# A change to a kernel

A Trainium2 kernel in raw Bass for eight cores. Each change is traced through the code before it is run; then its result is given, and at the end why.

## The inputs

The reference program's inputs, by name, type and shape, before any split over the cores:

~~~text
L0_attn_x: float32 [8, 2048, 1024]
L0_attn_fwd_a_logit: float32 [1024]
L0_attn_fwd_Wx: float32 [1024, 1024]
L0_attn_fwd_bx: float32 [1024]
L0_attn_fwd_Wgx: float32 [1024, 1024]
L0_attn_fwd_bgx: float32 [1024]
L0_attn_fwd_Wga: float32 [1024, 1024]
L0_attn_fwd_bga: float32 [1024]
L0_attn_fwd_Wo: float32 [1024, 1024]
L0_attn_fwd_bo: float32 [1024]
L0_attn_bwd_a_logit: float32 [1024]
L0_attn_bwd_Wx: float32 [1024, 1024]
L0_attn_bwd_bx: float32 [1024]
L0_attn_bwd_Wgx: float32 [1024, 1024]
L0_attn_bwd_bgx: float32 [1024]
L0_attn_bwd_Wga: float32 [1024, 1024]
L0_attn_bwd_bga: float32 [1024]
L0_attn_bwd_Wo: float32 [1024, 1024]
L0_attn_bwd_bo: float32 [1024]
L0_attn_ld_W: float32 [1024, 1024]
L0_attn_ld_b: float32 [1024]
L0_ffn_weights: float32 [1024, 1024]
L0_ffn_scale: float32 [1024]
L0_ffn_bias: float32 [1024]
~~~

## The kernel

This version passes the check below.

~~~python
import numpy as np
import concourse.bass as bass
import concourse.mybir as mybir
from concourse.bass_utils import run_bass_kernel_spmd
F32 = mybir.dt.float32
BF16 = mybir.dt.bfloat16
AF = mybir.ActivationFunctionType
ALU = mybir.AluOpType
D = 1024
S = 2048
B = 8
CH = 8
NT = 4
EPS = 1e-5
VEC_NAMES = ["af", "ab", "bxf", "bxb", "bgxf", "bgxb", "bgaf", "bgab",
             "bof", "bob"]
VCOL = {n: i * 8 for i, n in enumerate(VEC_NAMES)}
W_NAMES = ["Wxf", "Wxb", "Wgxf", "Wgxb", "Wgaf", "Wgab", "Wof", "Wob", "Wld", "Wffn"]
PLAN = [("L", t) for t in range(4)]
for q in range(1, 4):
    for g in range(4):
        PLAN += [("W", q, 2 * g), ("W", q, 2 * g + 1), ("F", 4 * q - 4 + g)]
    PLAN += [("L", 4 * q + t) for t in range(4)]
LAST = list(range(12, 16))
PLAN += [("F", t) for t in LAST]
FIN = {t: t - 4 for t in range(4, 16)}
def build_program():
    nc = bass.Bass("TRN2", target_bir_lowering=False)
    x_hbm = nc.dram_tensor("x", [128, 4 * 4096], F32, kind="ExternalInput")
    xt_hbm = nc.dram_tensor("xt", [S, D], F32, kind="ExternalInput")
    rows_hbm = nc.dram_tensor("rows", [3, D], F32, kind="ExternalInput")
    w_hbm = {}
    for wn in W_NAMES:
        w_hbm[wn] = nc.dram_tensor(wn, [128, CH * D], F32, kind="ExternalInput")
    vecs_hbm = nc.dram_tensor("vecs", [128, 8 * len(VEC_NAMES)], F32, kind="ExternalInput")
    out_hbm = nc.dram_tensor("out", [S, D], F32, kind="ExternalOutput")
    A1 = nc.alloc_sbuf_tensor("A1", [128, 16384], BF16)
    A2 = nc.alloc_sbuf_tensor("A2", [128, 16384], BF16)
    A3 = nc.alloc_sbuf_tensor("A3", [128, 16384], BF16)
    A4 = nc.alloc_sbuf_tensor("A4", [128, 16384], BF16)
    A5 = nc.alloc_sbuf_tensor("A5", [128, 16384], BF16)
    SL = nc.alloc_sbuf_tensor("SL", [128, 4096], BF16)
    WO = nc.alloc_sbuf_tensor("WO", [128, 16384], BF16)
    ldb_sb = nc.alloc_sbuf_tensor("ldb_sb", [128, 1024], F32)
    wt_sb = nc.alloc_sbuf_tensor("wt_sb", [128, 512], F32)
    stat_sb = nc.alloc_sbuf_tensor("stat_sb", [128, 2 * 16 * 5], F32)
    vecs_sb = nc.alloc_sbuf_tensor("vecs_sb", [128, 8 * len(VEC_NAMES)], F32)
    dvec_sb = nc.alloc_sbuf_tensor("dvec_sb", [128, 48], F32)
    ps = nc.alloc_psum_tensor("ps", [128, 4096], F32)
    def f32v(arena, byte_off, n):
        return arena.ap()[:, byte_off // 2: byte_off // 2 + 2 * n].bitcast(F32)
    def vcol(nm, o):
        return vecs_sb[:, VCOL[nm] + o: VCOL[nm] + o + 1]
    def bank(b, n=1):
        return ps.ap()[:, b * 512:(b + n) * 512]
    def wtile(base_ap, o, k):
        return base_ap[:, o * 1024 + k * 128: o * 1024 + (k + 1) * 128]
    def slab(wn, o):
        return w_hbm[wn].ap()[:, o * 1024:(o + 1) * 1024]
    def pair(ap2):
        return ap2.rearrange("p (c t) -> p c t", c=2)
    eps_ap = dvec_sb[:, 40:41]
    xp_ap = [f32v(A5, 4096 * i, 1024) for i in range(8)]
    xg3 = A1.ap().rearrange("p (k t) -> p k t", k=CH)
    gx_ap = [f32v(A4, 0, 2048), f32v(A5, 0, 2048)]
    ga_ap = [f32v(A4, 8192, 2048), f32v(A5, 8192, 2048)]
    ab_ap = [f32v(A4, 16384, 2048), f32v(A5, 16384, 2048)]
    slab_ap = [SL.ap()[:, i * 1024:(i + 1) * 1024] for i in range(4)]
    wof, wob = WO.ap()[:, 0:8192], WO.ap()[:, 8192:16384]
    wld = A3.ap()[:, 0:8192]
    def rowslab(base, k):
        return base[:, k * 1024:(k + 1) * 1024]
    def wsg(k):
        return (A4 if k < 4 else A5).ap()[:, 12288 + (k % 4) * 1024: 12288 + (k % 4 + 1) * 1024]
    def xf(i):
        return f32v(SL, (i % 2) * 4096, 1024) if i in (2, 3) else f32v(A4, (i % 2) * 4096, 1024)
    def g2(k):
        return A5.ap()[:, k * 512:(k + 1) * 512]
    def xr(t):
        return f32v(A4, 8192 + (t % 4) * 4096, 1024)
    def x1(t):
        base = A5.ap()[:, 4096:8192] if t < 12 else A2.ap()[:, 0:4096]
        return base[:, (t % 4) * 1024:(t % 4 + 1) * 1024]
    def x1t(q):
        base = A5.ap()[:, 8192:12288] if q < 3 else A2.ap()[:, 4096:8192]
        return base.rearrange("p (k t) -> p k t", k=CH)
    def ff(t):
        if t >= 12:
            return f32v(A1, (t - 12) * 4096, 1024)
        return f32v(SL, (t % 4) * 4096, 1024) if t % 4 < 2 else f32v(A3, 8192 + (t % 4) * 4096, 1024)
    fsc_row, fbi_row = f32v(A3, 24576, 1024), f32v(A3, 28672, 1024)
    def stat(norm, t, j):
        c = (norm * 16 + t) * 5 + j
        return stat_sb[:, c:c + 1]
    def tokens(hbm, t):
        return hbm.ap()[t * 128:(t + 1) * 128, :]
    TILES = [it for it in PLAN if it[0] != "W"]
    def tile_pair(it):
        return bank(4 + 2 * (TILES.index(it) % 2), 2)
    sem = nc.alloc_semaphore
    d_vecs = sem("d_vecs")
    d_xp = [sem(f"d_xp{i}") for i in range(8)]
    d_xp0b = sem("d_xp0b")
    d_wx = [sem(f"d_wx{i}") for i in range(16)]
    d_slab = [sem(f"d_slab{i}") for i in range(4)]
    d_wo = [sem(f"d_wo{i}") for i in range(16)]
    d_wld = [sem(f"d_wld{i}") for i in range(8)]
    d_wt = sem("d_wt")
    d_xf = [sem(f"d_xf{i}") for i in range(4)]
    d_xr = [sem(f"d_xr{i}") for i in range(4)]
    d_rows = [sem(f"d_rows{i}") for i in range(3)]
    d_x1t = [sem(f"d_x1t{i}") for i in range(4)]
    d_out = [sem(f"d_out{i}") for i in range(4)]
    d_last = [sem(f"d_last{i}") for i in range(len(LAST))]
    s_const = sem("s_const")
    s_ae = sem("s_ae")
    s_dvec = sem("s_dvec")
    s_warm = sem("s_warm")
    s_gelu = sem("s_gelu")
    s_p2 = sem("s_p2")
    s_xb = sem("s_xb")
    s_gx = sem("s_gx")
    s_ga = sem("s_ga")
    s_sig = sem("s_sig")
    s_a = sem("s_a")
    s_asq = sem("s_asq")
    s_t = sem("s_t")
    s_gxx = sem("s_gxx")
    s_xin = sem("s_xin")
    s_scan = sem("s_scan")
    s_sgn = sem("s_sgn")
    s_rows = sem("s_rows")
    s_wo = sem("s_wo")
    s_u = sem("s_u")
    s_g2 = sem("s_g2")
    s_xx = sem("s_xx")
    s_ld = sem("s_ld")
    s_r1 = sem("s_r1")
    s_sq1 = sem("s_sq1")
    s_m1 = sem("s_m1")
    s_var1 = sem("s_var1")
    s_ln1 = sem("s_ln1")
    s_rstd1 = sem("s_rstd1")
    s_x1 = sem("s_x1")
    s_ff = sem("s_ff")
    s_fs = sem("s_fs")
    s_fb = sem("s_fb")
    s_rl = sem("s_rl")
    s_r2 = sem("s_r2")
    s_sq2 = sem("s_sq2")
    s_m2 = sem("s_m2")
    s_var2 = sem("s_var2")
    s_ln2 = sem("s_ln2")
    s_rstd2 = sem("s_rstd2")
    s_nm2 = sem("s_nm2")
    s_o = sem("s_o")
    def store(e, t):
        e.wait_ge(s_o, t + 1)
        e.dma_start(tokens(out_hbm, t), ff(t)).then_inc(d_last[t - LAST[0]] if t in LAST else d_out[t % 4], 16)
    def load_xf(e, i):
        if i in (2, 3):
            e.wait_ge(s_gx, 16)
            e.wait_ge(s_ga, 16)
        if i >= 4:
            e.wait_ge(s_u, 2 * i - 6 if i < 6 else 2 * i - 2)
        e.dma_start(xf(i), x_hbm.ap()[:, i * 1024:(i + 1) * 1024]).then_inc(d_xf[i if i < 4 else i % 2], 16)
    def load_xr(e, t):
        e.dma_start(xr(t), tokens(xt_hbm, t)).then_inc(d_xr[t % 4], 16)
    def sync_program(e):
        x0 = x_hbm.ap()[:, 0:1024]
        e.dma_start(xp_ap[0][:, 0:512], x0[:, 0:512]).then_inc(d_xp[0], 16)
        e.dma_start(xp_ap[0][:, 512:1024], x0[:, 512:1024]).then_inc(d_xp0b, 16)
        for j in range(1, 16):
            if j == 4:
                e.wait_ge(d_wx[5], 16)
            if j >= 8:
                e.wait_ge(s_gelu, j - 6)
            e.dma_start(xp_ap[j % 8], x_hbm.ap()[:, j * 1024:(j + 1) * 1024]).then_inc(d_xp[j % 8], 16)
        e.dma_start(ldb_sb[:], row(0)).then_inc(d_rows[0], 16)
        for n in range(16):
            if n > 0:
                e.wait_ge(s_sgn, n)
            e.dma_start(wt_sb[:], w_hbm["Wffn"].ap()[:, n * 512:(n + 1) * 512]).then_inc(d_wt, 16)
        e.wait_ge(s_scan, 15)
        for i in range(4):
            load_xf(e, i)
        load_xr(e, 0)
        e.wait_ge(d_wld[4], 16)
        for t in range(1, 4):
            load_xr(e, t)
        load_xf(e, 4)
        load_xf(e, 5)
        e.wait_ge(s_gxx, 16)
        e.dma_start(fsc_row, row(1)).then_inc(d_rows[1], 16)
        e.dma_start(fbi_row, row(2)).then_inc(d_rows[2], 16)
        for t in range(16):
            e.wait_ge(s_x1, t + 1)
            if 4 <= t < 12:
                e.wait_ge(s_ff, t - 3)
            if t >= 12:
                e.wait_ge(s_wo, 32)
            e.dma_start_transpose(x1t(t // 4)[:, :, (t % 4) * 128:(t % 4 + 1) * 128], x1(t)
                                  ).then_inc(d_x1t[t % 4], 16)
            if t < 12:
                load_xr(e, t + 4)
            if t % 4 == 3:
                for i in range(t + 3, min(t + 7, 16)):
                    load_xf(e, i)
        for t in LAST:
            store(e, t)
        for i in range(len(LAST)):
            e.wait_ge(d_last[i], 16)
    def row(j):
        return bass.AP(rows_hbm, j * D, [[0, 128], [1, D]])
    def gpsimd_program(e):
        for k in range(CH):
            e.dma_start(A4.ap()[:, k * 1024:(k + 1) * 1024], slab("Wxf", k)).then_inc(d_wx[k], 16)
        e.wait_ge(d_xp[5], 32)
        for oc in range(CH):
            e.dma_start(A4.ap()[:, 8192 + oc * 1024: 8192 + (oc + 1) * 1024], slab("Wxb", oc)
                        ).then_inc(d_wx[8 + oc], 16)
        for n in range(16):
            o = n % CH
            names = ("Wgxf", "Wgaf") if n < 8 else ("Wgxb", "Wgab")
            if n >= 2:
                e.wait_ge(s_gx, n - 1)
            e.dma_start(slab_ap[n % 2], slab(names[0], o)).then_inc(d_slab[n % 2], 16)
            if n >= 2:
                e.wait_ge(s_ga, n - 1)
            e.dma_start(slab_ap[2 + n % 2], slab(names[1], o)).then_inc(d_slab[2 + n % 2], 16)
            e.dma_start(WO.ap()[:, n * 1024:(n + 1) * 1024], slab("Wof" if n < 8 else "Wob", o)
                        ).then_inc(d_wo[n], 16)
        e.wait_ge(s_ga, 16)
        e.wait_ge(s_gxx, 12)
        for k in range(CH):
            e.dma_start(rowslab(wld, k), slab("Wld", k)).then_inc(d_wld[k], 16)
        for t in range(LAST[0]):
            store(e, t)
        for i in range(4):
            e.wait_ge(d_out[i], 48)
    def tensor_program(e):
        def fwd(q, o, k):
            return e.matmul(bank(o), A4.ap()[:, k * 1024 + o * 128: k * 1024 + (o + 1) * 128],
                            A1.ap()[:, k * 2048 + q * 512: k * 2048 + (q + 1) * 512],
                            start=k == 0, stop=k == CH - 1)
        for k in range(6):
            e.wait_ge(s_gelu, [1, 2, 3, 3, 4, 4][k])
            e.wait_ge(d_wx[k], 16)
            for o in range(CH):
                fwd(0, o, k)
        e.wait_ge(s_gelu, 5)
        for o in range(CH):
            for k in range(6, CH):
                if o == 0:
                    e.wait_ge(d_wx[k], 16)
                mm = fwd(0, o, k)
            mm.then_inc(s_p2, 1)
        for k in range(6):
            if k % 2 == 0:
                e.wait_ge(s_gelu, 6 + k // 2)
            for o in range(4):
                if k == 0:
                    e.wait_ge(s_xb, o + 1)
                fwd(1, o, k)
        e.wait_ge(s_gelu, 9)
        for o in range(4):
            for k in range(6, CH):
                mm = fwd(1, o, k)
            mm.then_inc(s_p2, 1)
        for q in range(1, 4):
            for o in range(4 if q == 1 else 0, CH):
                e.wait_ge(s_xb, 8 * (q - 1) + o + 1)
                for k in range(CH):
                    if o == 0 and k % 2 == 0:
                        e.wait_ge(s_gelu, 4 * q + k // 2 + 2)
                    mm = fwd(q, o, k)
                mm.then_inc(s_p2, 1)
        for o in range(CH):
            e.wait_ge(d_wx[8 + o], 16)
            for q in range(4):
                u = 32 + 4 * o + q
                e.wait_ge(s_xb, u - 7)
                for k in range(CH):
                    mm = e.matmul(bank(u % 8), wtile(A4.ap()[:, 8192:16384], o, k),
                                  A1.ap()[:, k * 2048 + q * 512: k * 2048 + (q + 1) * 512],
                                  start=k == 0, stop=k == CH - 1)
                mm.then_inc(s_p2, 1)
        for n in range(16):
            xb = A2 if n < CH else A3
            for g in range(2):
                if n == 0:
                    e.wait_ge(s_xb, 60 + 4 * g)
                else:
                    e.wait_ge(s_sig, 2 * (n - 1) + g + 1)
                e.wait_ge(d_slab[2 * g + n % 2], 16 * (n // 2 + 1))
                for k in range(CH):
                    for t in range(NT):
                        mm = e.matmul(bank(4 * g + t), slab_ap[2 * g + n % 2][:, k * 128:(k + 1) * 128],
                                      xb.ap()[:, k * 2048 + t * 512: k * 2048 + (t + 1) * 512],
                                      start=k == 0, stop=k == CH - 1)
                mm.then_inc(s_ga if g else s_gx, 1)
        def hcol(arena, q, k):
            return arena.ap()[:, k * 2048 + q * 512: k * 2048 + (q + 1) * 512]
        e.wait_ge(s_scan, 8)
        for o in range(CH):
            e.wait_ge(s_sig, 31 + o // 4)
            e.wait_ge(d_wo[o], 16)
            for k in range(CH):
                e.matmul(bank(o), wtile(wof, o, k), hcol(A1, 0, k), start=k == 0, stop=False)
        for o in range(CH):
            e.wait_ge(d_wo[8 + o], 16)
            for k in range(CH):
                if o == 0:
                    e.wait_ge(s_scan, 8 + k + 1)
                mm = e.matmul(bank(o), wtile(wob, o, k), hcol(A2, 0, k), start=False, stop=k == CH - 1)
            mm.then_inc(s_wo, 1)
        def pair_free(it):
            i = TILES.index(it)
            if i < 2:
                e.wait_ge(s_g2, 6 + 2 * i)
            else:
                before = TILES[i - 2]
                e.wait_ge(s_r1 if before[0] == "L" else s_fs, before[1] + 1)
        def tile_matmuls(it, lhs, rhs, k):
            for h in range(2):
                mm = e.matmul(tile_pair(it)[:, h * 512:(h + 1) * 512], lhs, rhs[:, h * 512:(h + 1) * 512],
                              start=k == 0, stop=k == CH - 1)
            return mm
        for it in PLAN:
            if it[0] == "W":
                q, o = it[1], it[2]
                e.wait_ge(s_g2, 8 * q + o - 3 if o >= 4 else 8 * (q - 1) + o + 5)
                for k in range(CH):
                    e.matmul(bank(o % 4), wtile(wof, o, k), hcol(A1, q, k), start=k == 0, stop=False)
                for k in range(CH):
                    mm = e.matmul(bank(o % 4), wtile(wob, o, k), hcol(A2, q, k), start=False, stop=k == CH - 1)
                mm.then_inc(s_wo, 1)
            elif it[0] == "L":
                t = it[1]
                q, c = t // 4, (t % 4) * 128
                pair_free(it)
                for k in range(CH):
                    if c == 0:
                        e.wait_ge(s_g2, 8 * q + k + 1)
                    if t == 0:
                        e.wait_ge(d_wld[k], 16)
                    mm = tile_matmuls(it, g2(k)[:, c:c + 128], rowslab(wld, k), k)
                mm.then_inc(s_ld, 1)
            else:
                t = it[1]
                q, c = t // 4, (t % 4) * 128
                pair_free(it)
                e.wait_ge(d_x1t[t % 4], 16 * (q + 1))
                if t == 0:
                    e.wait_ge(s_sgn, 16)
                for k in range(CH):
                    mm = tile_matmuls(it, x1t(q)[:, k, c:c + 128], wsg(k), k)
                mm.then_inc(s_ff, 1)
    def scalar_program(e):
        e.dma_start(vecs_sb[:], vecs_hbm.ap()).then_inc(d_vecs, 16)
        e.wait_ge(s_const, 3)
        e.activation(dvec_sb[:, 43:44], dvec_sb[:, 42:43], AF.Gelu_apprx_tanh).then_inc(s_warm, 1)
        e.wait_ge(d_xp[0], 16)
        e.activation(xg3[:, 0, 0:512], xp_ap[0][:, 0:512], AF.Gelu_apprx_tanh).then_inc(s_gelu, 1)
        e.wait_ge(d_xp0b, 16)
        e.activation(xg3[:, 1, 0:512], xp_ap[0][:, 512:1024], AF.Gelu_apprx_tanh).then_inc(s_gelu, 1)
        for j in range(1, 16):
            q, c = j // 4, 2 * (j % 4)
            e.wait_ge(d_xp[j % 8], 16 * (j // 8 + 1))
            e.activation(xg3[:, c:c + 2, q * 512:(q + 1) * 512], pair(xp_ap[j % 8]), AF.Gelu_apprx_tanh
                         ).then_inc(s_gelu, 1)
        e.wait_ge(d_vecs, 16)
        e.activation(dvec_sb[:, 0:8], vecs_sb[:, VCOL["af"]:VCOL["af"] + 8], AF.Sigmoid).then_inc(s_ae, 1)
        e.activation(dvec_sb[:, 8:16], vecs_sb[:, VCOL["ab"]:VCOL["ab"] + 8], AF.Sigmoid).then_inc(s_ae, 1)
        for n in range(16):
            o, p = n % CH, n % 2
            e.wait_ge(s_gx, n + 1)
            if n >= 2:
                e.wait_ge(s_scan, n - 1)
            e.activation(gx_ap[p], bank(0, 4), AF.Sigmoid, bias=vcol("bgxf" if n < CH else "bgxb", o)
                         ).then_inc(s_sig, 1)
            e.wait_ge(s_ga, n + 1)
            e.activation(ga_ap[p], bank(4, 4), AF.Sigmoid, bias=vcol("bgaf" if n < CH else "bgab", o)
                         ).then_inc(s_sig, 1)
            e.wait_ge(s_a, n + 1)
            e.activation(ga_ap[p], ab_ap[p], AF.Square).then_inc(s_asq, 1)
            e.wait_ge(s_asq, n + 1)
            e.activation(ga_ap[p], ga_ap[p], AF.Sqrt, bias=1.0, scale=-1.0).then_inc(s_t, 1)
        def gelu_u(q, o):
            if q > 0 and o == 0:
                e.wait_ge(s_ld, 4 * q)
            e.wait_ge(s_u, 8 * q + o + 1)
            e.activation(g2(o), bank(o if q == 0 else o % 4), AF.Gelu_apprx_tanh, bias=dvec_sb[:, 16 + o:17 + o]
                         ).then_inc(s_g2, 1)
        def square1(t):
            e.wait_ge(s_r1, t + 1)
            if 4 <= t < 12:
                e.wait_ge(s_sq2, t - 3)
            if t >= 12:
                e.wait_ge(s_wo, 32)
            e.activation(x1(t), xr(t), AF.Square, scale=1.0 / 32, accum_out=stat(0, t, 1)).then_inc(s_sq1, 1)
        def rstd1(t):
            e.wait_ge(s_var1, t + 1)
            e.activation(stat(0, t, 4), stat(0, t, 3), AF.Ln, bias=eps_ap, scale=-1.0).then_inc(s_ln1, 1)
            e.wait_ge(s_ln1, t + 1)
            e.activation(stat(0, t, 4), stat(0, t, 4), AF.Exp, scale=-0.5).then_inc(s_rstd1, 1)
        def relu(t):
            e.wait_ge(s_fb, t + 1)
            e.activation(ff(t), ff(t), AF.Relu).then_inc(s_rl, 1)
        def square2(t):
            e.wait_ge(s_r2, t + 1)
            e.activation(x1(t), ff(t), AF.Square, bias=dvec_sb[:, 41:42], scale=1.0 / 32,
                         accum_out=stat(1, t, 1)).then_inc(s_sq2, 1)
        def rstd2(t):
            e.wait_ge(s_var2, t + 1)
            e.activation(stat(1, t, 4), stat(1, t, 3), AF.Ln, bias=eps_ap, scale=-1.0).then_inc(s_ln2, 1)
            e.wait_ge(s_ln2, t + 1)
            e.activation(stat(1, t, 4), stat(1, t, 4), AF.Exp, scale=-0.5).then_inc(s_rstd2, 1)
        def apply2(t):
            e.wait_ge(s_nm2, t + 1)
            e.activation(ff(t), ff(t), AF.Identity, bias=stat(1, t, 2), scale=stat(1, t, 4)).then_inc(s_o, 1)
        for o in range(CH):
            gelu_u(0, o)
        owed = None
        for it in PLAN:
            t = it[1]
            if it[0] == "W":
                gelu_u(it[1], it[2])
            elif it[0] == "L":
                square1(t)
            if owed is not None:
                square2(owed)
                owed = None
            if it[0] == "L":
                rstd1(t)
                if t in FIN:
                    rstd2(FIN[t])
                if t % 4 > 0 and t - 1 in FIN:
                    apply2(FIN[t - 1])
                if t % 4 == 3 and t in FIN:
                    apply2(FIN[t])
            if it[0] == "F":
                relu(t)
                owed = t
                if t - 1 in LAST:
                    rstd2(t - 1)
                if t - 2 in LAST:
                    apply2(t - 2)
        square2(LAST[-1])
        apply2(LAST[-2])
        rstd2(LAST[-1])
        apply2(LAST[-1])
    def vector_program(e):
        e.memset(eps_ap, EPS).then_inc(s_const, 1)
        e.memset(dvec_sb[:, 41:42], -100.0 / 32).then_inc(s_const, 1)
        e.memset(dvec_sb[:, 42:43], 0.0).then_inc(s_const, 1)
        e.wait_ge(d_vecs, 16)
        e.tensor_add(dvec_sb[:, 16:24], vecs_sb[:, VCOL["bof"]:VCOL["bof"] + 8],
                     vecs_sb[:, VCOL["bob"]:VCOL["bob"] + 8]).then_inc(s_dvec, 1)
        e.wait_ge(s_dvec, 1)
        e.tensor_scalar_mul(dvec_sb[:, 16:24], dvec_sb[:, 16:24], 0.5).then_inc(s_dvec, 1)
        e.wait_ge(s_dvec, 2)
        e.wait_ge(s_const, 3)
        for u in range(64):
            if u < 32:
                xb, q, o, bias = A2, u // 8, u % 8, "bxf"
            else:
                xb, q, o, bias = A3, u % 4, (u - 32) // 4, "bxb"
            e.wait_ge(s_p2, u + 1)
            e.tensor_scalar_add(xb.ap()[:, o * 2048 + q * 512: o * 2048 + (q + 1) * 512], bank(u % 8),
                                vcol(bias, o)).then_inc(s_xb, 1)
        e.wait_ge(s_xb, 64)
        e.wait_ge(s_ae, 2)
        for n in range(16):
            d, o, p = n // CH, n % CH, n % 2
            e.wait_ge(s_sig, 2 * n + 2)
            if n >= 2:
                e.wait_ge(s_scan, n - 1)
            e.tensor_single_scalar(ab_ap[p], ga_ap[p], dvec_sb[:, 8 * d + o: 8 * d + o + 1], ALU.mult
                                   ).then_inc(s_a, 1)
            e.tensor_mul(gx_ap[p], gx_ap[p], (A2 if d == 0 else A3).ap()[:, o * 2048:(o + 1) * 2048]
                         ).then_inc(s_gxx, 1)
            e.wait_ge(d_wt, 16 * (n + 1))
            e.tensor_scalar(wsg(n // 2)[:, (n % 2) * 512:(n % 2 + 1) * 512], wt_sb[:], 0.0, 0.5,
                            ALU.is_ge, ALU.subtract).then_inc(s_sgn, 1)
            e.wait_ge(s_gxx, n + 1)
            e.wait_ge(s_t, n + 1)
            e.tensor_mul(gx_ap[p], gx_ap[p], ga_ap[p]).then_inc(s_xin, 1)
            e.wait_ge(s_xin, n + 1)
            hv = (A1 if d == 0 else A2).ap()[:, o * 2048:(o + 1) * 2048]
            if d == 0:
                e.tensor_tensor_scan(hv, ab_ap[p], gx_ap[p], 0.0, ALU.mult, ALU.add).then_inc(s_scan, 1)
            else:
                e.tensor_tensor_scan(hv[:, ::-1], ab_ap[p][:, ::-1], gx_ap[p][:, ::-1], 0.0,
                                     ALU.mult, ALU.add).then_inc(s_scan, 1)
        def mix(q, o):
            i = 4 * q + o // 2
            e.wait_ge(s_wo, 8 * q + o + 1)
            e.wait_ge(d_xf[i if i < 4 else i % 2], 16 if i < 4 else 16 * (i // 2))
            b = bank(o if q == 0 else o % 4)
            e.scalar_tensor_tensor(b, b, 0.5, xf(i)[:, (o % 2) * 512:(o % 2 + 1) * 512], ALU.mult, ALU.add
                                   ).then_inc(s_u, 1)
        def residual(t):
            e.wait_ge(d_xr[t % 4], 16 * (t // 4 + 1))
            e.scalar_tensor_tensor(xr(t), xr(t), 2.0, ldb_sb[:], ALU.mult, ALU.add).then_inc(s_xx, 1)
        def res1(t):
            e.wait_ge(s_xx, t + 1)
            e.wait_ge(s_ld, t + 1)
            e.scalar_tensor_tensor(xr(t), tile_pair(("L", t)), 1.0, xr(t), ALU.mult, ALU.add,
                                   accum_out=stat(0, t, 0)).then_inc(s_r1, 1)
        def mean1(t):
            e.wait_ge(s_r1, t + 1)
            e.tensor_scalar_mul(stat(0, t, 2), stat(0, t, 0), 1.0 / D).then_inc(s_m1, 1)
        def var1(t):
            e.wait_ge(s_sq1, t + 1)
            e.wait_ge(s_m1, t + 1)
            e.scalar_tensor_tensor(stat(0, t, 3), stat(0, t, 2), stat(0, t, 2), stat(0, t, 1),
                                   ALU.mult, ALU.subtract).then_inc(s_var1, 1)
        def apply1(t):
            e.wait_ge(s_rstd1, t + 1)
            e.tensor_scalar(x1(t), xr(t), stat(0, t, 2), stat(0, t, 4), ALU.subtract, ALU.mult).then_inc(s_x1, 1)
        def scaled(t):
            e.wait_ge(s_ff, t + 1)
            if 4 <= t < 12:
                e.wait_ge(d_out[t % 4], 16 * (t // 4))
            e.tensor_tensor(ff(t), tile_pair(("F", t)), fsc_row, ALU.mult).then_inc(s_fs, 1)
        def biased(t):
            e.wait_ge(s_fs, t + 1)
            e.tensor_tensor(ff(t), ff(t), fbi_row, ALU.add).then_inc(s_fb, 1)
        def res2(t):
            e.wait_ge(s_rl, t + 1)
            e.scalar_tensor_tensor(ff(t), ff(t), 200.0, x1(t), ALU.min, ALU.add, accum_out=stat(1, t, 0)
                                   ).then_inc(s_r2, 1)
            e.wait_ge(s_r2, t + 1)
            e.tensor_scalar(stat(1, t, 2), stat(1, t, 0), 1.0 / D, -100.0, ALU.mult, ALU.add).then_inc(s_m2, 1)
        def var2(t):
            e.wait_ge(s_sq2, t + 1)
            e.wait_ge(s_m2, t + 1)
            e.scalar_tensor_tensor(stat(1, t, 3), stat(1, t, 2), stat(1, t, 2), stat(1, t, 1),
                                   ALU.mult, ALU.subtract).then_inc(s_var2, 1)
        def nmean2(t):
            e.wait_ge(s_rstd2, t + 1)
            e.scalar_tensor_tensor(stat(1, t, 2), stat(1, t, 0), -1.0 / D, stat(1, t, 4), ALU.mult, ALU.mult
                                   ).then_inc(s_nm2, 1)
        def rows_ready():
            e.wait_ge(d_rows[1], 16)
            e.tensor_scalar_mul(fsc_row, fsc_row, 2.0).then_inc(s_rows, 1)
            e.wait_ge(d_rows[2], 16)
            e.tensor_scalar_add(fbi_row, fbi_row, 100.0).then_inc(s_rows, 1)
            e.wait_ge(s_rows, 2)
        for o in range(CH):
            mix(0, o)
        e.wait_ge(d_rows[0], 16)
        residual(0)
        owed = None
        for it in PLAN:
            t = it[1]
            if it[0] == "W":
                q, o = it[1], it[2]
                mix(q, o)
                if owed is not None:
                    res2(owed)
                    owed = None
                if o % 2 == 1:
                    residual(4 * q + o // 2)
            elif it[0] == "L":
                res1(t)
                if t % 4 > 0:
                    apply1(t - 1)
                if owed is not None:
                    res2(owed)
                    owed = None
                if t in FIN:
                    var2(FIN[t])
                if t % 4 > 0 and t - 1 in FIN:
                    nmean2(FIN[t - 1])
                mean1(t)
                if t < 3:
                    residual(t + 1)
                var1(t)
                if t % 4 == 3:
                    apply1(t)
                    if t in FIN:
                        nmean2(FIN[t])
                if t == 3:
                    rows_ready()
            else:
                scaled(t)
                if owed is not None:
                    res2(owed)
                biased(t)
                if t - 1 in LAST:
                    var2(t - 1)
                if t - 2 in LAST:
                    nmean2(t - 2)
                owed = t
        res2(LAST[-1])
        nmean2(LAST[-2])
        var2(LAST[-1])
        nmean2(LAST[-1])
    with nc.Block() as block:
        @block.tensor
        def _(e):
            tensor_program(e)
        @block.vector
        def _(e):
            vector_program(e)
        @block.scalar
        def _(e):
            scalar_program(e)
        @block.sync
        def _(e):
            sync_program(e)
        @block.gpsimd
        def _(e):
            gpsimd_program(e)
    nc.finalize()
    return nc
_NC_CACHE = {}
def _blocked(w):
    return np.ascontiguousarray(
        w.reshape(8, 128, 8, 128).transpose(1, 2, 0, 3).reshape(128, 8192))
def _by_rows(w):
    return np.ascontiguousarray(w.reshape(8, 128, 1024).transpose(1, 0, 2).reshape(128, 8192))
def kernel(L0_attn_x, L0_attn_fwd_a_logit, L0_attn_fwd_Wx, L0_attn_fwd_bx,
           L0_attn_fwd_Wgx, L0_attn_fwd_bgx, L0_attn_fwd_Wga, L0_attn_fwd_bga,
           L0_attn_fwd_Wo, L0_attn_fwd_bo, L0_attn_bwd_a_logit, L0_attn_bwd_Wx,
           L0_attn_bwd_bx, L0_attn_bwd_Wgx, L0_attn_bwd_bgx, L0_attn_bwd_Wga,
           L0_attn_bwd_bga, L0_attn_bwd_Wo, L0_attn_bwd_bo, L0_attn_ld_W,
           L0_attn_ld_b, L0_ffn_weights, L0_ffn_scale, L0_ffn_bias):
    x = np.asarray(L0_attn_x, dtype=np.float32)
    assert x.shape == (B, S, D)
    if "nc" not in _NC_CACHE:
        _NC_CACHE["nc"] = build_program()
    nc = _NC_CACHE["nc"]
    wmap = {
        "Wxf": _by_rows(np.asarray(L0_attn_fwd_Wx, np.float32)),
        "Wxb": _blocked(np.asarray(L0_attn_bwd_Wx, np.float32)),
        "Wgxf": _blocked(np.asarray(L0_attn_fwd_Wgx, np.float32)),
        "Wgxb": _blocked(np.asarray(L0_attn_bwd_Wgx, np.float32)),
        "Wgaf": _blocked(np.asarray(L0_attn_fwd_Wga, np.float32)),
        "Wgab": _blocked(np.asarray(L0_attn_bwd_Wga, np.float32)),
        "Wof": _blocked(np.asarray(L0_attn_fwd_Wo, np.float32)),
        "Wob": _blocked(np.asarray(L0_attn_bwd_Wo, np.float32)),
        "Wld": _by_rows(np.asarray(L0_attn_ld_W, np.float32)),
        "Wffn": _by_rows(np.ascontiguousarray(np.asarray(L0_ffn_weights, np.float32).T)),
    }
    vecs = np.zeros((128, 8 * len(VEC_NAMES)), np.float32)
    rows = np.stack([np.asarray(v, np.float32) for v in (L0_attn_ld_b, L0_ffn_scale, L0_ffn_bias)])
    vv = {
        "af": L0_attn_fwd_a_logit, "ab": L0_attn_bwd_a_logit,
        "bxf": L0_attn_fwd_bx, "bxb": L0_attn_bwd_bx,
        "bgxf": L0_attn_fwd_bgx, "bgxb": L0_attn_bwd_bgx,
        "bgaf": L0_attn_fwd_bga, "bgab": L0_attn_bwd_bga,
        "bof": L0_attn_fwd_bo, "bob": L0_attn_bwd_bo,
    }
    for nm, v in vv.items():
        vecs[:, VCOL[nm]:VCOL[nm] + 8] = np.asarray(v, np.float32).reshape(8, 128).T
    in_maps = []
    for b in range(B):
        m = {"x": np.ascontiguousarray(x[b].reshape(4, 512, 8, 128).transpose(3, 0, 2, 1).reshape(128, 16384)),
             "xt": x[b], "rows": rows, "vecs": vecs}
        m.update(wmap)
        in_maps.append(m)
    res = run_bass_kernel_spmd(nc, in_maps, core_ids=list(range(B)))
    out = np.empty((B, S, D), np.float32)
    for b in range(B):
        out[b] = np.asarray(res.results[b]["out"]).reshape(S, D)
    return out
~~~

## The check

Each version is built for the chip and then run in the instruction-level simulator with its race detector on. The run must end, and the outputs must be finite and agree with the reference within bounds. A version can fail by a data race, a semaphore race, a deadlock, NaN or inf, wrong values, a read of memory that it has not written, or a refusal by the build. The simulator fills memory that was never written with NaN and refuses most reads of bytes that still belong to an earlier tile. The race detector takes semaphore waits and drains, with what follows from them, as order. Queue order serves between TensorE's matmuls and transposes, except in the row-tile case below; on another engine it does not order a compute instruction's write after an earlier compute instruction's read, whatever the distance. It also counts as data races, when nothing orders them, two engines on one PSUM bank and 32-partition quadrant, reads included; two matmuls from different row tiles of one tiling mode into one bank and quadrant; and two Pool instructions in which different Q7 cores both read or both write the same 16 partitions, the cores being counted from each operand's start partition. A wait on an engine's compute instruction covers its earlier compute instructions. Most reads of SBUF or PSUM bytes last written under another tensor's name are refused, padding included.

## Change 1, to the kernel above

~~~diff
--- before.py
+++ after.py
@@ -33,6 +33,7 @@
     for wn in W_NAMES:
         w_hbm[wn] = nc.dram_tensor(wn, [128, CH * D], F32, kind="ExternalInput")
     vecs_hbm = nc.dram_tensor("vecs", [128, 8 * len(VEC_NAMES)], F32, kind="ExternalInput")
+    x1s_hbm = nc.dram_tensor("x1s", [4, 128, D], BF16, kind="Internal")
     out_hbm = nc.dram_tensor("out", [S, D], F32, kind="ExternalOutput")
     A1 = nc.alloc_sbuf_tensor("A1", [128, 16384], BF16)
     A2 = nc.alloc_sbuf_tensor("A2", [128, 16384], BF16)
@@ -81,9 +82,11 @@
     def x1(t):
         base = A5.ap()[:, 4096:8192] if t < 12 else A2.ap()[:, 0:4096]
         return base[:, (t % 4) * 1024:(t % 4 + 1) * 1024]
-    def x1t(q):
-        base = A5.ap()[:, 8192:12288] if q < 3 else A2.ap()[:, 4096:8192]
-        return base.rearrange("p (k t) -> p k t", k=CH)
+    def x1t(t):
+        base = A5.ap()[:, 8192:12288] if t < 12 else A2.ap()[:, 4096:8192]
+        return base[:, (t % 4) * 1024:(t % 4 + 1) * 1024]
+    def x1b(t):
+        return A4.ap()[:, 4096 + (t % 4) * 2048: 4096 + (t % 4) * 2048 + 1024]
     def ff(t):
         if t >= 12:
             return f32v(A1, (t - 12) * 4096, 1024)
@@ -109,6 +112,7 @@
     d_xf = [sem(f"d_xf{i}") for i in range(4)]
     d_xr = [sem(f"d_xr{i}") for i in range(4)]
     d_rows = [sem(f"d_rows{i}") for i in range(3)]
+    d_x1s = [sem(f"d_x1s{i}") for i in range(4)]
     d_x1t = [sem(f"d_x1t{i}") for i in range(4)]
     d_out = [sem(f"d_out{i}") for i in range(4)]
     d_last = [sem(f"d_last{i}") for i in range(len(LAST))]
@@ -142,6 +146,7 @@
     s_ln1 = sem("s_ln1")
     s_rstd1 = sem("s_rstd1")
     s_x1 = sem("s_x1")
+    s_x1b = sem("s_x1b")
     s_ff = sem("s_ff")
     s_fs = sem("s_fs")
     s_fb = sem("s_fb")
@@ -194,15 +199,16 @@
         e.dma_start(fsc_row, row(1)).then_inc(d_rows[1], 16)
         e.dma_start(fbi_row, row(2)).then_inc(d_rows[2], 16)
         for t in range(16):
-            e.wait_ge(s_x1, t + 1)
-            if 4 <= t < 12:
-                e.wait_ge(s_ff, t - 3)
-            if t >= 12:
-                e.wait_ge(s_wo, 32)
-            e.dma_start_transpose(x1t(t // 4)[:, :, (t % 4) * 128:(t % 4 + 1) * 128], x1(t)
-                                  ).then_inc(d_x1t[t % 4], 16)
-            if t < 12:
-                load_xr(e, t + 4)
+            if t >= 4:
+                e.wait_ge(d_x1t[t % 4], 16 * (t // 4))
+            e.wait_ge(s_x1b, t + 1)
+            for a in range(4):
+                e.dma_start(bass.AP(x1s_hbm, (t % 4) * 128 * D + a * 256, [[D, 32], [32 * D, 4], [1, 256]]),
+                            x1b(t)[32 * a:32 * a + 32, :].rearrange("p (b n) -> p b n", b=4)
+                            ).then_inc(d_x1s[t % 4], 16)
+            if 1 <= t < 13:
+                e.wait_ge(d_x1s[(t - 1) % 4], 64 * ((t - 1) // 4 + 1))
+                load_xr(e, t + 3)
             if t % 4 == 3:
                 for i in range(t + 3, min(t + 7, 16)):
                     load_xf(e, i)
@@ -234,8 +240,15 @@
         e.wait_ge(s_gxx, 12)
         for k in range(CH):
             e.dma_start(rowslab(wld, k), slab("Wld", k)).then_inc(d_wld[k], 16)
-        for t in range(LAST[0]):
-            store(e, t)
+        for t in range(16):
+            e.wait_ge(d_x1s[t % 4], 64 * (t // 4 + 1))
+            if 4 <= t < 12:
+                e.wait_ge(s_ff, t - 3)
+            if t >= 12:
+                e.wait_ge(s_wo, 32)
+            e.dma_start(x1t(t), x1s_hbm.ap()[t % 4, :, :]).then_inc(d_x1t[t % 4], 16)
+            if t >= 4:
+                store(e, t - 4)
         for i in range(4):
             e.wait_ge(d_out[i], 48)
     def tensor_program(e):
@@ -354,7 +367,7 @@
                 if t == 0:
                     e.wait_ge(s_sgn, 16)
                 for k in range(CH):
-                    mm = tile_matmuls(it, x1t(q)[:, k, c:c + 128], wsg(k), k)
+                    mm = tile_matmuls(it, x1t(t)[:, k:D:CH], wsg(k), k)
                 mm.then_inc(s_ff, 1)
     def scalar_program(e):
         e.dma_start(vecs_sb[:], vecs_hbm.ap()).then_inc(d_vecs, 16)
@@ -519,6 +532,10 @@
         def apply1(t):
             e.wait_ge(s_rstd1, t + 1)
             e.tensor_scalar(x1(t), xr(t), stat(0, t, 2), stat(0, t, 4), ALU.subtract, ALU.mult).then_inc(s_x1, 1)
+        def turned(t):
+            e.wait_ge(s_x1, t + 1)
+            e.transpose(x1b(t).rearrange("p (b j k) -> p b k j", b=4, k=CH),
+                        x1(t).rearrange("p (k b i) -> p b k i", b=4, k=CH)).then_inc(s_x1b, 1)
         def scaled(t):
             e.wait_ge(s_ff, t + 1)
             if 4 <= t < 12:
@@ -567,6 +584,7 @@
                 res1(t)
                 if t % 4 > 0:
                     apply1(t - 1)
+                    turned(t - 1)
                 if owed is not None:
                     res2(owed)
                     owed = None
@@ -580,6 +598,7 @@
                 var1(t)
                 if t % 4 == 3:
                     apply1(t)
+                    turned(t)
                     if t in FIN:
                         nmean2(FIN[t])
                 if t == 3:
~~~

### Trace

1. The diff in its order.
   - `x1s_hbm`: new internal DRAM buffer, four slots of 128 by 1024 BF16.
   - `x1t` becomes one 1024-column slot per tile in A5[8192:12288] or A2[4096:8192]; `x1b(t)` is new, in A4.
   - New semaphores `d_x1s[0..3]` and `s_x1b`.
   - Sync loop: the DMA transpose and its waits go; four stores to DRAM come in, and `load_xr(e, t + 3)` replaces `load_xr(e, t + 4)` under another wait.
   - Pool loop: 16 trips that load `x1t` back, with `store(e, t - 4)`.
   - F matmuls read `x1t(t)[:, k:D:CH]`.
   - `turned(t)`: new VectorE transpose, called after `apply1`.

2. Does the index algebra turn the tile correctly? The Trainium skill (VectorE) states that this engine transposes 32×32 blocks only. With input columns k\*128+b\*32+i and output columns b\*256+j\*8+k, partition 32a+i receives x1[32a+j, k\*128+b\*32+i]. The store for a writes row b\*32+i, column a\*256+j\*8+k, which is token\*8+k. Reading `k:D:CH` gives 128 tokens of chunk k, with partition p holding feature k\*128+p. That matches `wsg(k)`. The largest offset in a slot is 31\*1024+3\*32768+768+255 = 131071, the slot's last element, so the values are right and in bounds.

3. Is each operand legal? Both transpose operands are BF16 in SBUF with three free dims and dim 0 stepping one row. The DMA sources start at partitions 0, 32, 64 and 96 and keep partitions in dim 0. The matmul's stationary step of 8 is a plain element step. No printed line gives a reason for refusal.

4. Does `x1b(t)` damage live data? It starts at element 4096+(t%4)\*2048, the first half of `xr(t)`, which holds 2048 BF16 elements. The last readers of `xr(t)` are `square1(t)` and `apply1(t)`. `turned` waits `s_x1 >= t + 1`, and `apply1` waited `s_rstd1`, which follows the square through `s_var1`. Both reads are finished. `xf` ends at element 4096 and `wsg` starts at 12288, so neither is touched.

5. Is `x1(t)` overwritten while `turned` reads it? `square1(t+4)` waits `s_r1 >= t + 5`, incremented by `res1(t+4)`, which VectorE issues after `turned(t)`; a wait on a compute instruction covers the engine's earlier compute instructions. `square2(t)` waits `s_r2`, also issued later on that engine. The removed transpose DMA was the other reader, and it is gone.

6. Are the DMA counts sound? One tile adds 4\*16 = 64 to `d_x1s[t % 4]`; the waits are 64, 128, 192, 256. Tile t+4's stores follow sync's wait on `d_x1t[t % 4]`, which follows Pool's wait on tile t's 64. `x1t` slot reuse for t = 4..11 waits `s_ff >= t - 3`. For t = 12 the target is A2 and the wait is `s_wo >= 32`; tile 12's data also needs L(12), which TensorE runs after F(11). No increment meets a wrong wait.

7. Are all `xr` tiles loaded? Tiles 0..3 load before the loop. With `if 1 <= t < 13`, trips 1..12 load tiles 4..15 into the slot of tile t-1, after `d_x1s[(t - 1) % 4]` reaches 64\*((t-1)//4+1). The slot's previous reader, the store of `x1b(t-1)`, has completed. Every load is present; the open question is when each is issued.

8. When does sync issue xr(7)? From t + 3 = 7, it is trip t = 4. That trip first runs `e.wait_ge(d_x1t[0], 16)`, then `e.wait_ge(s_x1b, 5)`, then four stores, then the wait on `d_x1s[3]`, and only then `load_xr(e, 7)`. The old loop issued it in trip 3, after `s_x1 >= 4`.

9. When does VectorE need xr(7)? PLAN for q = 1 is W(1,0), W(1,1), F(0), W(1,2), W(1,3), F(1), W(1,4), W(1,5), F(2), W(1,6), W(1,7), F(3), L(4), L(5), L(6), L(7). In a W step, `if o % 2 == 1: residual(4 * q + o // 2)`. At W(1,7) that is `residual(7)`, which runs `e.wait_ge(d_xr[3], 32)`. `load_xr(e, 3)` supplied 16; the second 16 comes only from xr(7).

10. When does VectorE raise `s_x1b` to 5? L(0)..L(3) call turned(0), (1), (2), and at L(3) `turned(2)` then, from `t % 4 == 3`, `turned(3)`; each tile is turned once, so the count is 4. The fifth, `turned(4)`, is called at L(5) after `apply1(4)`. L(5) comes after W(1,7) in VectorE's own program.

11. Does anything break this ring? Trips 1, 2 and 3 load xr(4), (5) and (6), so `residual(4)`, `(5)` and `(6)` pass at W(1,1), W(1,3) and W(1,5). Trip 3 also issues `load_xf` 6..9, with waits `s_u >= 10, 12, 14, 16` for the four. The first W step mixing with xf(6) is o = 4, and `s_u >= 10` needs W(1,1) only; 12 needs W(1,3). xf(8) needs 14, reached by W(1,5), and xf(9) needs 16, reached at `mix(1, 7)`, which is before `residual(7)`. So sync does reach trip 4, and there it waits for 5 with the count at 4. VectorE stands at `d_xr[3] >= 32` with 16. No other line increments `s_x1b`, and no other DMA adds to `d_xr[3]`.

12. Does Pool hang earlier? Its trip 0 follows the Wld loads and waits `d_x1s[0] >= 64`, which sync's trip 0 supplies; trips 1..3 are alike. In trip 4 it waits for tile 4's stores, so it is held by the same ring, not ahead of it.

13. Layout, values and buffer reuse hold in every place tested. The remaining fault is the ring of steps 8 to 11: sync holds xr(7) behind `s_x1b >= 5`, while VectorE holds `turned(4)` behind xr(7). It depends on no timing and appears on every schedule, before tile 4's residual sum is taken. The run is forecast to stop with these waits unsatisfied.

Verdict before the run: it deadlocks (chance of passing: 3 in 100).

### Result

The version deadlocked.

~~~text
DeadlockException: Deadlock detected!
simulate(): machine quiescent with 5 timeline(s) still parked — deadlock:
  Core 0: SP waits for DVE, DVE waits for SP.
  Core 0: SP is stuck at I-4399 (EventSemaphore, just before kernel.py:206): s_x1b (Sem212) is 4 and must be >= 5. DVE I-3389 (StreamTranspose, kernel.py:537) would add 1, but comes 27 instructions after I-3362, where DVE is stuck; 11 more instructions would add to it.
  Core 0: DVE is stuck at I-3362 (EventSemaphore, just before kernel.py:518): d_xr3 (Sem162) is 16 and must be >= 32. SP I-4405 (DMACopy, kernel.py:173) would add 16, but comes 6 instructions after I-4399, where SP is stuck; 2 more instructions would add to it.
  Core 0: PE is stuck at I-2216 (EventSemaphore, just before kernel.py:339): s_fs (Sem214) is 3 and must be >= 4. DVE I-3365 (TensorTensor, kernel.py:543) would add 1, but comes 3 instructions after I-3362, where DVE is stuck; 12 more instructions would add to it.
  Core 0: ACT is stuck at I-4017 (EventSemaphore, just before kernel.py:422): s_fb (Sem215) is 3 and must be >= 4. DVE I-3367 (TensorTensor, kernel.py:546) would add 1, but comes 5 instructions after I-3362, where DVE is stuck; 12 more instructions would add to it.
  Core 0: PL is stuck at I-4625 (EventSemaphore, just before kernel.py:249): d_x1s0 (Sem166) is 64 and must be >= 128. SP I-4400 (DMACopy, kernel.py:206) would add 16, but comes 1 instruction after I-4399, where SP is stuck; 11 more instructions would add to it.
~~~

## Trying a fix

Step 11 found this ring: SP at kernel.py:206 needs `s_x1b` 5 but has 4; DVE at kernel.py:518 needs `d_xr3` 32 but has 16. PE, ACT and PL follow. The delayed `load_xr(e, t + 3)` caused it; each trip must reload its own tile's slot after its stores.

~~~diff
--- before.py
+++ after.py
@@ -207,7 +207,7 @@
                             x1b(t)[32 * a:32 * a + 32, :].rearrange("p (b n) -> p b n", b=4)
                             ).then_inc(d_x1s[t % 4], 16)
-            if 1 <= t < 13:
-                e.wait_ge(d_x1s[(t - 1) % 4], 64 * ((t - 1) // 4 + 1))
-                load_xr(e, t + 3)
+            if t < 12:
+                e.wait_ge(d_x1s[t % 4], 64 * (t // 4 + 1))
+                load_xr(e, t + 4)
             if t % 4 == 3:
                 for i in range(t + 3, min(t + 7, 16)):
~~~

Trip 3 now issues xr(7) after `s_x1b >= 4` and its own 64 store counts, so `residual(7)` no longer depends on `turned(4)`; trips 7 and 11 gain the same order for xr(11) and xr(15). Trips 0 to 11 load tiles 4 to 15 exactly once, and the wait still protects `x1b(t)`. The remaining risk is a fault beyond tile 4 that the deadlock hid, in the DRAM slot reuse or Pool's interleaved stores; their counts recount soundly. Chance of passing: 86 in 100.

The patched version passed the check.

The pass confirms that the ring is gone and that the rest of the run meets the check; the patched version was not run on a chip. The patch cures the fault, in trips 7 and 11 too. In "each trip must reload its own tile's slot", "must" is too strong: xr(4) was loaded in trip 1 in time. SP gives up the lag that let the next tile's stores be issued before it waited for this tile's.

## Why change 1 failed

An engine parked on a semaphore does not reach its later instructions, so program order in the code decides the case. Before the change, `load_xr(e, t + 4)` stood inside trip t, so xr(7) left in trip 3, ahead of any wait on tile 4. The semaphore waits are real instructions, so a chip would hang too (not run); the Trainium skill's page on debugging hangs lists unsatisfiable semaphore waits as a cause.

The trace in hindsight. The forecast was right, by the right cause. Steps 8 to 10 decided it, and step 11's `s_u` counts hold. Its clause "no other DMA adds to `d_xr[3]`" is too wide, since the loads of xr(11) and xr(15) add to it too; SP issues them after xr(7), so the ring stands.

Step 5 is false in "The removed transpose DMA was the other reader, and it is gone": `res2(t)` also reads `x1(t)`. The retained `e.wait_ge(s_sq2, t - 3)` orders that read before `square1` of the next tile in the slot, so the conclusion stands.

The patched version's pass supports the layout, values and buffer reuse of steps 2 to 7 in the simulator. It changes only the reload of `xr` and the store wait before it, so the transpose, the stores and the loads of `x1t` ran as the change wrote them.

To carry over. When a prefetch moves to a later loop trip, list the waits that now precede it on its engine. Check that none needs a count which is raised, directly or through other engines, only after the consumer has waited for the prefetched tile. Check every tile; here only the last of each group of four that the loop loads, xr(7), xr(11) and xr(15), has such a ring.
